# A change to a kernel

A Trainium2 kernel in raw Bass. Each change is traced through the code before it is run; then its result is given, and at the end why.

## The inputs

From the reference program:

~~~python
kernel_name = 'mk_rec_standalone_d1_rec_r8_13c186'
_drawn_inputs = setup_inputs
def setup_inputs(seed: int=0):
    np.random.seed(seed)
    _w = jnp.asarray
    def _rec_inputs():
        import jax
        import jax.numpy as jnp
        _rk = jax.random.key(seed)
        r_x = jax.random.randint(jax.random.fold_in(_rk, 1), (512, 26, 8), 0, 125000, jnp.int32)
        return r_x
    r_x = _rec_inputs()
    def _L0_rec_setup():
        import jax, jax.numpy as jnp
        import numpy as np
        V = 125000
        D = 64
        F = 26
        L = 8
        B = 512
        IN_DIM = F * D
        HIDDENS = (1024, 1024, 512)
        key = jax.random.key(seed)
        ks = jax.random.split(key, 4 + 4 * len(HIDDENS))
        inp = {}
        inp['x'] = jax.random.randint(ks[0], (B, F, L), 0, V, dtype=jnp.int64)
        inp['emb_table'] = jax.random.normal(ks[1], (V, D), dtype=jnp.float32) * 0.01
        ki = 2
        for i, h in enumerate(HIDDENS):
            inp[f'w1_{i}'] = jax.random.normal(ks[ki], (IN_DIM, h), dtype=jnp.float32) * 0.02
            inp[f'b1_{i}'] = jnp.zeros((h,), dtype=jnp.float32)
            inp[f'w2_{i}'] = jax.random.normal(ks[ki + 1], (h, IN_DIM), dtype=jnp.float32) * 0.02
            inp[f'b2_{i}'] = jnp.zeros((IN_DIM,), dtype=jnp.float32)
            ki += 2
        inp['lin_w'] = jax.random.normal(ks[ki], (IN_DIM, 1), dtype=jnp.float32) * 0.02
        inp['lin_b'] = jnp.zeros((1,), dtype=jnp.float32)
        return inp
    _L0_rec_all = _L0_rec_setup()
    _L0_rec_in = {k: v for k, v in _L0_rec_all.items() if k in ('emb_table', 'w1_0', 'b1_0', 'w2_0', 'b2_0', 'w1_1', 'b1_1', 'w2_1', 'b2_1', 'w1_2', 'b1_2', 'w2_2', 'b2_2', 'lin_w', 'lin_b')}
    del _L0_rec_all
    return {'r_x': r_x, 'L0_rec_emb_table': _L0_rec_in['emb_table'], 'L0_rec_w1_0': _L0_rec_in['w1_0'], 'L0_rec_b1_0': _L0_rec_in['b1_0'], 'L0_rec_w2_0': _L0_rec_in['w2_0'], 'L0_rec_b2_0': _L0_rec_in['b2_0'], 'L0_rec_w1_1': _L0_rec_in['w1_1'], 'L0_rec_b1_1': _L0_rec_in['b1_1'], 'L0_rec_w2_1': _L0_rec_in['w2_1'], 'L0_rec_b2_1': _L0_rec_in['b2_1'], 'L0_rec_w1_2': _L0_rec_in['w1_2'], 'L0_rec_b1_2': _L0_rec_in['b1_2'], 'L0_rec_w2_2': _L0_rec_in['w2_2'], 'L0_rec_b2_2': _L0_rec_in['b2_2'], 'L0_rec_lin_w': _L0_rec_in['lin_w'], 'L0_rec_lin_b': _L0_rec_in['lin_b']}
def setup_inputs(seed=0):
    import zlib
    import numpy as np
    out = dict(_drawn_inputs(seed))
    spreads = {'L0_rec_b1_0': (0.0, 0.8),
     'L0_rec_b2_0': (0.0, 0.429),
     'L0_rec_b1_1': (0.0, 0.8),
     'L0_rec_b2_1': (0.0, 0.8),
     'L0_rec_b1_2': (0.0, 2.0),
     'L0_rec_b2_2': (0.0, 2.0)}
    factors = {'L0_rec_emb_table': 8.0,
     'L0_rec_w1_0': 8.0,
     'L0_rec_w2_0': 8.0,
     'L0_rec_w1_1': 8.0,
     'L0_rec_w1_2': 6.874,
     'L0_rec_w2_2': 3.453}
    for name, (base, spread) in spreads.items():
        noise = np.random.default_rng([zlib.crc32(name.encode()), seed]).standard_normal(out[name].shape)
        drawn = base * np.exp(spread * noise) if base else spread * noise
        out[name] = jnp.asarray(drawn.astype(out[name].dtype))
    for name, factor in factors.items():
        out[name] = (out[name] * factor).astype(out[name].dtype)
    return out
~~~

## The kernel

This version passes the check below.

~~~python
from contextlib import ExitStack
import concourse.bass as bass
from concourse import mybir
F32 = mybir.dt.float32
I32 = mybir.dt.int32
ALU = mybir.AluOpType
ACT = mybir.ActivationFunctionType
AX = mybir.AxisListType
P = 128
BATCH, FIELDS, LOOKUPS, DIM = 512, 26, 8, 64
IN_DIM = FIELDS * DIM
HIDDENS = (1024, 1024, 512)
LAYERS = len(HIDDENS)
FC = IN_DIM // P
FPC = P // DIM
HC = [h // P for h in HIDDENS]
QUADS = 4
QCHUNKS = FC // QUADS
REST = P // QUADS
QUAD = QCHUNKS * P + REST
TILES = [32, 128, 128, 128, 64, 32]
LAST = len(TILES) - 1
FIRST_ROW = [sum(TILES[:t]) for t in range(len(TILES))]
ASIDE = {(128, 64): [1, 2, 2, 2, 2], (64, 32): [1, 2, 3, 2, 2]}
REDUCED = {(32, 128): [0, 1, 1, 0], (128, 128): [0, 2, 2, 1], (128, 64): [1, 4, 4, 1], (64, 32): [1, 5, 4, 1]}
REDUCED_IN = [REDUCED[pair] for pair in zip(TILES, TILES[1:])] + [[0] * 4]
REDUCED_BEFORE = [0] + [sum(r) for r in REDUCED_IN[:-1]]
BAG_UNITS = [4, 4, 4, 1]
RING, LAST_RING = 64, 32
AREA = 16
LOADED_FIRST = 2 * FPC * LOOKUPS
SLOTS = 7
HEAD = 2
class Block:
    def __init__(self, first, width, base, chunks):
        self.first, self.width, self.base, self.chunks = first, width, base, chunks
class Tile:
    def __init__(self, t):
        self.t, self.m = t, TILES[t]
        self.side = P // self.m
        self.small = self.side > 1
        self.lookups = LOOKUPS // self.side
        self.columns = FPC * self.lookups
        self.last = t == LAST
        self.aside = sum(ASIDE.get((TILES[t - 1], self.m), [])) if t else 0
        self.bag_units = [1] * FC if self.small else BAG_UNITS
    def h_blocks(self, n):
        share = HIDDENS[n] // self.side
        if self.small and n == 0:
            return [Block(0, share, 0, share // P)]
        width = max(P, share // 2)
        return [Block(at, width, at // P, width // P) for at in range(0, share, width)]
    def f_blocks(self):
        quads = QUADS // self.side
        if quads > 1:
            return [Block(s * QUAD, QUAD, s * QCHUNKS, QCHUNKS) for s in range(quads)]
        return [Block(0, 2 * P, 0, 2), Block(2 * P, QUAD - 2 * P, 2, 1)]
    def rests(self):
        quads = QUADS // self.side
        return [(j, s * QUAD + QCHUNKS * P) for j in range(self.side) for s in range(quads)]
    def order(self, blocks, chunks):
        share = chunks // self.side
        return [(j * share + block.base + i, u) for u, block in enumerate(blocks)
                for j in range(self.side) for i in range(block.chunks)]
    def h_order(self, n):
        return self.order(self.h_blocks(n), HC[n])
    def f_order(self):
        return self.order(self.f_blocks(), FC - 1) + [(FC - 1, len(self.f_blocks()))]
    def bag_order(self):
        return list(enumerate(u for u, count in enumerate(self.bag_units) for _ in range(count)))
    def blocks_of(self, p):
        return self.f_blocks() if p % 2 else self.h_blocks(p // 2)
    def order_of(self, p):
        if p % 2:
            return self.h_order(p // 2)
        return self.f_order() if p else self.bag_order()
    def bankwise(self, p):
        if p % 2:
            return HC[p // 2] // 2 if self.side == 4 else 4
        return {1: 3, 2: 1, 4: 4 if p else 1}[self.side]
    def head(self, p):
        return HEAD if p and len(self.blocks_of(p - 1)) > 1 else 0
    def steps(self, p):
        count, blocks = len(self.order_of(p)), len(self.blocks_of(p))
        begin, head, whole = (0 if p else self.aside), self.head(p), count - self.bankwise(p)
        return ([(at, 0) for at in range(begin, head)]
                + [(at, s) for at in range(begin, whole) for s in range(1 if at < head else 0, blocks)]
                + [(at, s) for s in range(blocks) for at in range(max(begin, whole), count) if s or at >= head])
    def turns_at(self, p):
        whole = len(self.order_of(p)) - self.bankwise(p)
        return self.steps(p).index((whole + (self.bankwise(p) - 1) // 2, 1)) if len(self.blocks_of(p)) > 1 else None
    def aside_at(self, p):
        counts = [] if self.last or not ALL[self.t + 1].aside else ASIDE[self.m, TILES[self.t + 1]]
        if not p or not counts or not counts[p - 1]:
            return {}, {}
        done, count = sum(counts[:p - 1]), counts[p - 1]
        begin, end = self.head(p), len(self.steps(p)) - 2
        if p % 2 == 0:
            units = [u for _, u in self.order_of(p)]
            begin = self.steps(p).index((units.index(1), 0))
        if self.turns_at(p) is not None:
            end = min(end, self.turns_at(p))
        turned = {begin + (end - begin) * i // count: done + i for i in range(count)}
        multiplied = {begin + (end - begin) * (2 * i + 1) // (2 * count) + 1: done + i for i in range(count)}
        return turned, multiplied
ALL = [Tile(t) for t in range(len(TILES))]
def units_before(t, p=0):
    def of(tile, q):
        return len(tile.blocks_of(q)) + q % 2
    return sum(of(tile, q) for tile in ALL[:t] for q in range(2 * LAYERS)) + sum(of(ALL[t], q) for q in range(p))
def features_before(t, n=0):
    return sum(LAYERS * (len(tile.f_blocks()) + 1) for tile in ALL[:t]) + n * (len(ALL[t].f_blocks()) + 1)
def banks_before(t, p=0):
    return (sum(len(tile.blocks_of(q)) for tile in ALL[:t] for q in range(2 * LAYERS))
            + sum(len(ALL[t].blocks_of(q)) for q in range(p)))
def bag_units_before(t):
    return sum(len(tile.bag_units) for tile in ALL[:t])
class Chunk:
    def __init__(self, t, k, begin, index):
        self.t, self.k, self.begin, self.index = t, k, begin, index
        self.columns = ALL[t].columns
        self.after = 0
def lay_out_chunks():
    chunks, held, at = [], [0] * RING, 0
    index = 0
    for tile in ALL:
        if tile.last:
            at = 0
        for k in range(FC):
            limit = LAST_RING if tile.last else RING
            if at + tile.columns > limit:
                at = 0
            chunk = Chunk(tile.t, k, at, index)
            chunk.after = max(held[at:at + tile.columns])
            for c in range(at, at + tile.columns):
                held[c] = len(chunks) + 1
            chunks.append(chunk)
            at += tile.columns
            index += tile.columns
    return chunks, held
CHUNKS, HELD = lay_out_chunks()
COLUMNS = sum(c.columns for c in CHUNKS)
LANDINGS = 20
def landed(at):
    return sum(16 * CHUNKS[i].columns for i in range(at % LANDINGS, at + 1, LANDINGS))
def lay_out_slabs():
    uses = []
    for tile in ALL:
        for p in range(2 * LAYERS):
            order, last = tile.order_of(p), len(tile.blocks_of(p)) - 1
            multiplied = tile.aside_at(p)[1]
            for i, (at, s) in enumerate(tile.steps(p)):
                if p % 2 == 0 and s == last:
                    uses.append((tile.t, p // 2, order[at][0]))
                if i in multiplied:
                    uses.append((tile.t + 1, 0, multiplied[i]))
    return uses
USES = lay_out_slabs()
USE = {use: i for i, use in enumerate(USES)}
def lay_out_homes():
    areas = [SLOTS + a for a in range(RING // AREA)]
    w2 = SLOTS + len(areas)
    inner = USE[LAST, 1, ALL[LAST].f_order()[0][0]]
    ring = [(inner + i) % SLOTS for i in range(SLOTS)]
    ends = areas[LAST_RING // AREA:] + ring + areas[:LAST_RING // AREA]
    ends += [w2 + i for i in range(len(USES) - inner - len(ends))]
    return [i % SLOTS for i in range(inner)] + ends
HOMES = lay_out_homes()
def loads(i):
    return HOMES[:i + 1].count(HOMES[i])
def used_before(i):
    return max([at + 1 for at in range(i) if HOMES[at] == HOMES[i]], default=0)
IDENT, HALVES, QUARTERS = 0, P, P + P // 2
CONSTS = P + P // 2 + P // 4
B1 = [0, HC[0], HC[0] + HC[1]]
B2 = [sum(HC) + FC * n for n in range(3)]
LIN_W = sum(HC) + 3 * FC
PARAMS = LIN_W + FC
BIAS_ROWS = 2 * LAYERS * QUADS
def of_block(ap, tile, block):
    return ap.rearrange("p (j c) b -> p c j b", j=tile.side)[:, block.base:block.base + block.chunks]
def by_side(ap, tile, block):
    return ap[:, 0:block.chunks * P].rearrange("p (i j b) -> p i j b", i=block.chunks, j=tile.side)
def recommender(nc, idx_d, table_d, consts_d, params_d, biases_d, lin_b_d, w1_d, w2_d, out_d):
    with ExitStack() as ctx:
        def sb(name, shape, dt=F32):
            return ctx.enter_context(nc.sbuf_tensor(name, shape, dt))
        def sem(name):
            return ctx.enter_context(nc.semaphore(name))
        idx_all = sb("idx_all", [P, COLUMNS], I32)
        rows = sb("rows", [P, RING * DIM])
        bags = sb("bags", [P, FC, P])
        feats = [sb("feat0", [P, FC, P]), sb("feat1", [P, FC, P // 2])]
        hidden = sb("hidden", [P, max(HC), P])
        by_batch = sb("by_batch", [P, QUADS * QUAD])
        consts = sb("consts", [P, CONSTS])
        params = sb("params", [P, PARAMS])
        biases = sb("biases", [BIAS_ROWS, QUAD])
        lin_b = sb("lin_b", [1, 1])
        y = sb("y", [1, P])
        slots = [sb(f"slot{i}", [P, max(HIDDENS)]) for i in range(SLOTS)]
        w2 = [sb(f"w2_{n}_sb", [P, HC[n], IN_DIM]) for n in range(3)]
        ident = consts[:, IDENT:IDENT + P]
        sums = {2: consts[:, HALVES:HALVES + P // 2], 4: consts[:, QUARTERS:QUARTERS + P // 4]}
        places = []
        for tile in ALL:
            places.append(1 - places[-1] if tile.aside else 0)
        def feat_of(tile):
            return feats[places[tile.t]][:, :, 0:tile.m]
        def slab_at(slot, width):
            if slot < SLOTS:
                return slots[slot][:, 0:width]
            area = slot - SLOTS
            if area < RING // AREA:
                return rows[:, area * AREA * DIM:area * AREA * DIM + width]
            at = area - RING // AREA
            if at < 2:
                return w2[0][:, at, 0:width]
            at -= 2
            return w2[0][:, 2 + at // 3, at % 3 * 512:at % 3 * 512 + width]
        def bank(name):
            return ctx.enter_context(nc.psum_tensor(name, [P, 512], F32))
        acc = [bank(f"acc{i}") for i in range(QUADS)]
        first_acc = bank("first_acc")
        turned = [bank(f"turned{i}") for i in range(2)]
        lin_ps = bank("lin_ps")
        def sum_of(tile, p, s):
            return first_acc if tile.small and p == 0 else acc[s]
        def bag_bank(tile, u):
            return lin_ps if u < tile.aside else turned[u % 2]
        first_idx_in = sem("first_idx_in")
        idx_in = sem("idx_in")
        small_in = sem("small_in")
        w2_in = [sem(f"w2_{n}_in") for n in range(3)]
        slab_in = {slot: sem(f"slab_in{slot}") for slot in sorted(set(HOMES))}
        slabs_used = sem("slabs_used")
        rows_in = [sem(f"rows_in{i}") for i in range(LANDINGS)]
        rows_added = sem("rows_added")
        bags_turned = sem("bags_turned")
        bags_copied = sem("bags_copied")
        bank_done = sem("bank_done")
        bank_copied = sem("bank_copied")
        unit_turned = sem("unit_turned")
        unit_added = sem("unit_added")
        unit_ready = sem("unit_ready")
        lin_done = sem("lin_done")
        y_ready = sem("y_ready")
        stored = sem("stored")
        block = ctx.enter_context(nc.Block())
        @block.sync
        def _(sp):
            sp.dma_start(idx_all[:, 0:LOADED_FIRST], idx_d[:, 0:LOADED_FIRST]).then_inc(first_idx_in, 16)
            sp.dma_start(idx_all[:, LOADED_FIRST:], idx_d[:, LOADED_FIRST:]).then_inc(idx_in, 16)
            sp.dma_start(consts[:, :], consts_d).then_inc(small_in, 16)
            sp.dma_start(params[:, :], params_d).then_inc(small_in, 16)
            sp.dma_start(biases[:, :], biases_d).then_inc(small_in, 16)
            sp.dma_start(lin_b[:, :], lin_b_d).then_inc(small_in, 16)
            for i, (t, n, k) in enumerate(USES):
                slot, before = HOMES[i], used_before(i)
                if before:
                    sp.wait_ge(slabs_used, before)
                if SLOTS <= slot < SLOTS + RING // AREA:
                    area = (slot - SLOTS) * AREA
                    sp.wait_ge(rows_added, max(HELD[area:area + AREA]))
                elif slot >= SLOTS + RING // AREA and not before:
                    sp.wait_ge(bank_done, banks_before(LAST, 2))
                sp.dma_start(slab_at(slot, HIDDENS[n]), w1_d[n][k * P:(k + 1) * P, :]).then_inc(slab_in[slot], 16)
            sp.wait_ge(y_ready, len(TILES))
            sp.dma_start(out_d[:, FIRST_ROW[LAST]:BATCH], y[:, 0:TILES[LAST]]).then_inc(stored, 16)
            sp.wait_ge(stored, 16 * len(TILES))
        @block.gpsimd
        def _(pool):
            pool.wait_ge(first_idx_in, 16)
            for at, chunk in enumerate(CHUNKS):
                if chunk.index <= LOADED_FIRST < chunk.index + chunk.columns:
                    pool.wait_ge(idx_in, 16)
                if chunk.after:
                    pool.wait_ge(rows_added, chunk.after)
                for g in range(chunk.columns):
                    nc.gpsimd.indirect_dma_start(
                        rows[:, (chunk.begin + g) * DIM:(chunk.begin + g + 1) * DIM], None, table_d,
                        bass.IndirectOffsetOnAxis(ap=idx_all[:, chunk.index + g:chunk.index + g + 1], axis=0),
                    ).then_inc(rows_in[at % LANDINGS], 16)
        @block.vector
        def _(dve):
            def add_rows(t, k):
                at = t * FC + k
                chunk = CHUNKS[at]
                dve.wait_ge(rows_in[at % LANDINGS], landed(at))
                if t and k == 0:
                    dve.wait_ge(bags_turned, bag_units_before(t))
                gathered = rows[:, chunk.begin * DIM:(chunk.begin + chunk.columns) * DIM]
                nc.vector.tensor_reduce(
                    bags[:, k, :].rearrange("p (f d) -> p f d", f=FPC),
                    gathered.rearrange("p (f l d) -> p f d l", f=FPC, d=DIM),
                    AX.X, ALU.add).then_inc(rows_added, 1)
            def add_features(u, features, turned_ap):
                dve.wait_ge(unit_turned, u + 1)
                nc.vector.tensor_tensor(features, turned_ap, features, ALU.add).then_inc(unit_added, 1)
            for tile in ALL:
                t, m, feat = tile.t, tile.m, feat_of(tile)
                for k in range(REDUCED_BEFORE[t], FC):
                    add_rows(t, k)
                done = 0
                for n in range(LAYERS + 1):
                    for _ in range(REDUCED_IN[t][n]):
                        add_rows(t + 1, done)
                        done += 1
                    if n < LAYERS:
                        u = units_before(t, 2 * n + 1)
                        for b in tile.f_blocks():
                            add_features(u, of_block(feat[:, 0:FC - 1], tile, b), by_side(turned[u % 2], tile, b))
                            u += 1
                        add_features(u, feat[:, FC - 1], turned[u % 2][:, 0:m])
        @block.scalar
        def _(act):
            for n in range(LAYERS):
                act.dma_start(w2[n][:, :, :], w2_d[n].rearrange("(k p) n -> p k n", p=P)).then_inc(w2_in[n], 16)
            def copy_bags(tile, u):
                begin, count = sum(tile.bag_units[:u]), tile.bag_units[u]
                act.wait_ge(bags_turned, bag_units_before(tile.t) + u + 1)
                nc.scalar.activation(feat_of(tile)[:, begin:begin + count],
                                     bag_bank(tile, u)[:, 0:count * tile.m].rearrange("p (k b) -> p k b", k=count),
                                     ACT.Copy).then_inc(bags_copied, 1)
            def copy_bank(tile, p, s):
                b = tile.blocks_of(p)[s]
                act.wait_ge(bank_done, banks_before(tile.t, p) + s + 1)
                nc.scalar.activation(by_batch[:, b.first:b.first + b.width], sum_of(tile, p, s)[:, 0:b.width],
                                     ACT.Copy).then_inc(bank_copied, 1)
            def rectify_hidden(tile, n, s):
                b, u = tile.h_blocks(n)[s], units_before(tile.t, 2 * n) + s
                act.wait_ge(unit_turned, u + 1)
                if tile.small:
                    last = nc.scalar.activation(of_block(hidden[:, 0:HC[n], 0:tile.m], tile, b),
                                                by_side(turned[u % 2], tile, b), ACT.Relu)
                else:
                    for i in range(b.chunks):
                        at = B1[n] + b.base + i
                        last = nc.scalar.activation(hidden[:, b.base + i, :], turned[u % 2][:, i * P:(i + 1) * P],
                                                    ACT.Relu, bias=params[:, at:at + 1])
                last.then_inc(unit_ready, 1)
            def rectify_features(tile, n, s):
                feat, blocks = feat_of(tile), tile.f_blocks()
                act.wait_ge(unit_added, features_before(tile.t, n) + s + 1)
                if tile.small and s < len(blocks):
                    features = of_block(feat[:, 0:FC - 1], tile, blocks[s])
                    last = nc.scalar.activation(features, features, ACT.Relu)
                elif tile.small:
                    last = nc.scalar.activation(feat[:, FC - 1], feat[:, FC - 1], ACT.Relu)
                else:
                    for k in range(blocks[s].base, blocks[s].base + blocks[s].chunks) if s < len(blocks) else [FC - 1]:
                        last = nc.scalar.activation(feat[:, k], feat[:, k], ACT.Relu,
                                                    bias=params[:, B2[n] + k:B2[n] + k + 1])
                last.then_inc(unit_ready, 1)
            act.wait_ge(small_in, 64)
            for tile in ALL:
                t, m = tile.t, tile.m
                for u in range(tile.aside, len(tile.bag_units)):
                    copy_bags(tile, u)
                for p in range(2 * LAYERS):
                    n, blocks = p // 2, tile.blocks_of(p)
                    for k in sorted(tile.aside_at(p)[0].values()):
                        copy_bags(ALL[t + 1], k)
                    copy_first = tile.last and p == 2 * LAYERS - 1
                    for s in range(len(blocks) + 1):
                        if copy_first and s < len(blocks):
                            copy_bank(tile, p, s)
                        if s and p % 2:
                            rectify_features(tile, n, s - 1)
                        elif s:
                            rectify_hidden(tile, n, s - 1)
                        if not copy_first and s < len(blocks):
                            copy_bank(tile, p, s)
                    if p % 2:
                        rectify_features(tile, n, len(blocks))
                if t:
                    act.wait_ge(stored, 16 * t)
                act.wait_ge(lin_done, t + 1)
                nc.scalar.activation(y[:, 0:m], lin_ps[0:1, 0:m], ACT.Sigmoid,
                                     bias=lin_b[0:1, 0:1]).then_inc(y_ready, 1)
                if not tile.last:
                    act.wait_ge(y_ready, t + 1)
                    act.dma_start(out_d[:, FIRST_ROW[t]:FIRST_ROW[t] + m], y[:, 0:m]).then_inc(stored, 16)
        @block.tensor
        def _(pe):
            def turn_bags(tile, u):
                begin, count, m = sum(tile.bag_units[:u]), tile.bag_units[u], tile.m
                unit = bag_units_before(tile.t) + u
                pe.wait_ge(rows_added, tile.t * FC + begin + count)
                if u >= 2:
                    pe.wait_ge(bags_copied, unit - 1)
                for i in range(count):
                    out, bag = bag_bank(tile, u)[:, i * m:(i + 1) * m], bags[:, begin + i, :]
                    if tile.small:
                        last = nc.tensor.matmul(out, bag, sums[tile.side], start=True, stop=True)
                    else:
                        last = nc.tensor.transpose(out, bag, ident)
                last.then_inc(bags_turned, 1)
            def turn(tile, p, s):
                b, u = tile.blocks_of(p)[s], units_before(tile.t, p) + s
                pe.wait_ge(bank_copied, banks_before(tile.t, p) + s + 1)
                if u >= 2:
                    pe.wait_ge(unit_ready, u - 1)
                for i in range(b.chunks):
                    at = b.first + i * P
                    last = nc.tensor.transpose(turned[u % 2][:, i * P:(i + 1) * P], by_batch[:, at:at + P], ident)
                last.then_inc(unit_turned, 1)
            def turn_rest(tile, p):
                m, u = tile.m, units_before(tile.t, p) + len(tile.blocks_of(p))
                pe.wait_ge(unit_ready, u - 1)
                for q, (j, rest) in enumerate(tile.rests()):
                    last = nc.tensor.matmul(turned[u % 2][q * REST:(q + 1) * REST, 0:m], by_batch[:, rest:rest + REST],
                                            ident[:, j * m:(j + 1) * m], start=True, stop=True)
                last.then_inc(unit_turned, 1)
            def add_bias(tile, p, s):
                n, b, m = p // 2, tile.blocks_of(p)[s], tile.m
                quad = QUAD if p % 2 else HIDDENS[n] // QUADS
                for j in range(tile.side):
                    at = j * QUADS // tile.side * quad + b.first
                    for column in range(0, b.width, quad):
                        row = (0 if p % 2 else LAYERS * QUADS) + n * QUADS + (at + column) // quad
                        width, first = min(b.width, quad), (at + column) % quad
                        last = nc.tensor.matmul(sum_of(tile, p, s)[j * m:(j + 1) * m, column:column + width],
                                                ident[0:BIAS_ROWS, row:row + 1].to_broadcast([BIAS_ROWS, m]),
                                                biases[:, first:first + width], start=column == 0, stop=False)
                return last
            def first_step(tile, k, stop):
                use, share = USE[tile.t, 0, k], HIDDENS[0] // tile.side
                slab = slab_at(HOMES[use], HIDDENS[0])
                pe.wait_ge(bags_copied, bag_units_before(tile.t) + k + 1)
                pe.wait_ge(slab_in[HOMES[use]], 16 * loads(use))
                for j in range(tile.side):
                    last = nc.tensor.matmul(first_acc[j * tile.m:(j + 1) * tile.m, 0:share], feat_of(tile)[:, k],
                                            slab[:, j * share:(j + 1) * share], start=False, stop=stop)
                return last
            def product(tile, p):
                t, m, n, side = tile.t, tile.m, p // 2, tile.side
                order, blocks, steps = tile.order_of(p), tile.blocks_of(p), tile.steps(p)
                head, turns_at = tile.head(p), tile.turns_at(p)
                turned_at, multiplied_at = tile.aside_at(p)
                source = hidden[:, :, 0:m] if p % 2 else feat_of(tile)
                share = (IN_DIM if p % 2 else HIDDENS[n]) // side
                before, ends = len(blocks) - 1, len(order) - 1
                def arrive(at):
                    k, unit = order[at]
                    if at == 0 or unit != order[at - 1][1]:
                        if p == 0:
                            if tile.last or unit == 0:
                                turn_bags(tile, unit)
                            if not tile.last and unit + 1 < len(tile.bag_units):
                                turn_bags(tile, unit + 1)
                            pe.wait_ge(bags_copied, bag_units_before(t) + unit + 1)
                        else:
                            if p % 2 == 0 and unit == 1:
                                turn_rest(tile, p - 1)
                            pe.wait_ge(unit_ready, units_before(t, p - 1) + unit + 1)
                    if p % 2 == 0:
                        use = USE[t, n, k]
                        pe.wait_ge(slab_in[HOMES[use]], 16 * loads(use))
                def step(at, s):
                    k = order[at][0]
                    weights = w2[n][:, k, :] if p % 2 else slab_at(HOMES[USE[t, n, k]], HIDDENS[n])
                    for j in range(side):
                        column = j * share + blocks[s].first
                        last = nc.tensor.matmul(acc[s][j * m:(j + 1) * m, 0:blocks[s].width], source[:, k],
                                                weights[:, column:column + blocks[s].width],
                                                start=at == 0 and not tile.small, stop=at == ends)
                        if p % 2 and at == s == j == 0 and not tile.small:
                            last.then_inc(slabs_used, 1)
                    return last
                if tile.small and head:
                    begun = add_bias(tile, p, 0)
                    if p % 2:
                        begun.then_inc(slabs_used, 1)
                for i, (at, s) in enumerate(steps):
                    if i == head:
                        if p:
                            turn(tile, p - 1, len(tile.blocks_of(p - 1)) - 1)
                        if tile.small:
                            for later in range(1 if head else 0, len(blocks)):
                                begun = add_bias(tile, p, later)
                                if p % 2 and later == 0:
                                    begun.then_inc(slabs_used, 1)
                    if s == 0:
                        arrive(at)
                    last = step(at, s)
                    if at == ends:
                        last.then_inc(bank_done, 1)
                    elif p % 2 == 0 and s == before:
                        last.then_inc(slabs_used, 1)
                    if i in multiplied_at:
                        first_step(ALL[t + 1], multiplied_at[i], False).then_inc(slabs_used, 1)
                    if i in turned_at:
                        turn_aside(ALL[t + 1], turned_at[i])
                    if i == turns_at:
                        turn(tile, p, 0)
                    elif turns_at is not None and s > 1 and at - (len(order) - tile.bankwise(p)) == (
                            tile.bankwise(p) - 1) // 2:
                        turn(tile, p, s - 1)
            def turn_aside(tile, k):
                if k == 0:
                    pe.wait_ge(y_ready, tile.t - 1)
                    add_bias(tile, 0, 0)
                turn_bags(tile, k)
            def first_product(tile):
                if not tile.aside:
                    add_bias(tile, 0, 0)
                for k in range(tile.aside, FC):
                    if k in (tile.aside, FC - 1):
                        turn_bags(tile, k)
                    if k + 1 < FC - 1:
                        turn_bags(tile, k + 1)
                    last = first_step(tile, k, k == FC - 1)
                    last.then_inc(*((slabs_used, 1) if k < FC - 1 else (bank_done, 1)))
            pe.wait_ge(small_in, 64)
            for n in range(LAYERS):
                pe.wait_ge(w2_in[n], 16)
            for tile in ALL:
                t, m = tile.t, tile.m
                for p in range(2 * LAYERS):
                    if tile.small and p == 0:
                        first_product(tile)
                    else:
                        product(tile, p)
                blocks = tile.f_blocks()
                turn(tile, 2 * LAYERS - 1, len(blocks) - 1)
                if t:
                    pe.wait_ge(y_ready, t)
                for at, (k, unit) in enumerate(tile.f_order()):
                    if unit == 1 and tile.f_order()[at - 1][1] == 0:
                        turn_rest(tile, 2 * LAYERS - 1)
                    pe.wait_ge(unit_ready, units_before(t, 2 * LAYERS - 1) + unit + 1)
                    last = nc.tensor.matmul(lin_ps[0:1, 0:m], params[:, LIN_W + k:LIN_W + k + 1], feat_of(tile)[:, k],
                                            start=at == 0, stop=at == FC - 1)
                last.then_inc(lin_done, 1)
def kernel(**inputs):
    import numpy as np
    import concourse.bacc as bacc
    from concourse.bass_utils import run_bass_kernel_spmd
    def given(name):
        return np.ascontiguousarray(inputs["L0_rec_" + name])
    x = np.asarray(inputs["r_x"])
    def by_partition(tile):
        part = x[FIRST_ROW[tile.t]:FIRST_ROW[tile.t] + tile.m]
        part = part.reshape(tile.m, FIELDS, tile.side, tile.lookups).transpose(2, 0, 1, 3)
        return part.reshape(P, FIELDS * tile.lookups)
    idx = np.ascontiguousarray(np.concatenate([by_partition(tile) for tile in ALL], axis=1))
    consts = np.zeros((P, CONSTS), np.float32)
    consts[:, IDENT:IDENT + P] = np.eye(P)
    consts[:, HALVES:HALVES + P // 2] = np.tile(np.eye(P // 2), (2, 1))
    consts[:, QUARTERS:QUARTERS + P // 4] = np.tile(np.eye(P // 4), (4, 1))
    def on_partitions(a):
        return a.reshape(-1, P).T
    params = np.ascontiguousarray(np.concatenate(
        [on_partitions(given(f"b1_{n}")) for n in range(3)] + [on_partitions(given(f"b2_{n}")) for n in range(3)]
        + [on_partitions(given("lin_w"))], axis=1))
    def quads(w):
        rows = w.shape[0]
        whole = w[:, :QUADS * QCHUNKS * P].reshape(rows, QUADS, QCHUNKS * P)
        rest = w[:, QUADS * QCHUNKS * P:].reshape(rows, QUADS, REST)
        return np.ascontiguousarray(np.concatenate([whole, rest], axis=2).reshape(rows, IN_DIM))
    biases = np.zeros((BIAS_ROWS, QUAD), np.float32)
    for n in range(3):
        biases[n * QUADS:(n + 1) * QUADS] = quads(given(f"b2_{n}").reshape(1, IN_DIM)).reshape(QUADS, QUAD)
        row = (LAYERS + n) * QUADS
        biases[row:row + QUADS, 0:HIDDENS[n] // QUADS] = given(f"b1_{n}").reshape(QUADS, HIDDENS[n] // QUADS)
    arrays = {"idx": idx, "table": given("emb_table"), "consts_in": consts, "params_in": params, "biases_in": biases,
              "lin_b_in": given("lin_b").reshape(1, 1)}
    for n in range(3):
        arrays[f"w1_{n}"] = given(f"w1_{n}")
        arrays[f"w2_{n}"] = quads(given(f"w2_{n}"))
    nc = bacc.Bacc("TRN2", target_bir_lowering=False, num_devices=1)
    d = {name: nc.dram_tensor(name, a.shape, mybir.dt.from_np(a.dtype), kind="ExternalInput").ap()
         for name, a in arrays.items()}
    out = nc.dram_tensor("out", (1, BATCH), F32, kind="ExternalOutput").ap()
    recommender(nc, d["idx"], d["table"], d["consts_in"], d["params_in"], d["biases_in"], d["lin_b_in"],
                [d[f"w1_{n}"] for n in range(3)], [d[f"w2_{n}"] for n in range(3)], out)
    r = run_bass_kernel_spmd(nc, [arrays], core_ids=[0])
    return r.results[0]["out"].reshape(BATCH, 1)
~~~

## The check

Each version is built for the chip and then run in the instruction-level simulator with its race detector on. The run must end, and the outputs must be finite and agree with the reference within bounds. A version can fail by a data race, a semaphore race, a deadlock, NaN or inf, wrong values, a read of memory that it has not written, or a refusal by the build. The simulator fills memory that was never written with NaN and refuses most reads of bytes that still belong to an earlier tile.

## Change 1, to the kernel above

~~~diff
--- before.py
+++ after.py
@@ -18,11 +18,12 @@
 QCHUNKS = FC // QUADS
 REST = P // QUADS
 QUAD = QCHUNKS * P + REST
-TILES = [32, 128, 128, 128, 64, 32]
+TILES = [128, 128, 64, 64, 32, 32, 32, 32]
 LAST = len(TILES) - 1
 FIRST_ROW = [sum(TILES[:t]) for t in range(len(TILES))]
-ASIDE = {(128, 64): [1, 2, 2, 2, 2], (64, 32): [1, 2, 3, 2, 2]}
-REDUCED = {(32, 128): [0, 1, 1, 0], (128, 128): [0, 2, 2, 1], (128, 64): [1, 4, 4, 1], (64, 32): [1, 5, 4, 1]}
+ASIDE = {(128, 64): [1, 2, 2, 2, 2], (64, 64): [1, 1, 2, 1, 2], (64, 32): [1, 3, 3, 2, 2], (32, 32): [1, 2, 2, 2, 1]}
+REDUCED = {(128, 128): [0, 2, 2, 1], (128, 64): [1, 4, 4, 1], (64, 64): [1, 3, 3, 1], (64, 32): [1, 6, 4, 1],
+           (32, 32): [1, 4, 3, 1]}
 REDUCED_IN = [REDUCED[pair] for pair in zip(TILES, TILES[1:])] + [[0] * 4]
 REDUCED_BEFORE = [0] + [sum(r) for r in REDUCED_IN[:-1]]
 BAG_UNITS = [4, 4, 4, 1]
@@ -176,7 +177,7 @@
 B2 = [sum(HC) + FC * n for n in range(3)]
 LIN_W = sum(HC) + 3 * FC
 PARAMS = LIN_W + FC
-BIAS_ROWS = 2 * LAYERS * QUADS
+BIAS_ROWS = LAYERS * QUADS
 def of_block(ap, tile, block):
     return ap.rearrange("p (j c) b -> p c j b", j=tile.side)[:, block.base:block.base + block.chunks]
 def by_side(ap, tile, block):
@@ -195,7 +196,7 @@
         by_batch = sb("by_batch", [P, QUADS * QUAD])
         consts = sb("consts", [P, CONSTS])
         params = sb("params", [P, PARAMS])
-        biases = sb("biases", [BIAS_ROWS, QUAD])
+        biases = sb("biases", [BIAS_ROWS, max(HIDDENS) // QUADS])
         lin_b = sb("lin_b", [1, 1])
         y = sb("y", [1, P])
         slots = [sb(f"slot{i}", [P, max(HIDDENS)]) for i in range(SLOTS)]
@@ -243,6 +244,7 @@
         unit_turned = sem("unit_turned")
         unit_added = sem("unit_added")
         unit_ready = sem("unit_ready")
+        residual_ready = sem("residual_ready")
         lin_done = sem("lin_done")
         y_ready = sem("y_ready")
         stored = sem("stored")
@@ -297,6 +299,7 @@
             def add_features(u, features, turned_ap):
                 dve.wait_ge(unit_turned, u + 1)
                 nc.vector.tensor_tensor(features, turned_ap, features, ALU.add).then_inc(unit_added, 1)
+            dve.wait_ge(small_in, 64)
             for tile in ALL:
                 t, m, feat = tile.t, tile.m, feat_of(tile)
                 for k in range(REDUCED_BEFORE[t], FC):
@@ -306,6 +309,11 @@
                     for _ in range(REDUCED_IN[t][n]):
                         add_rows(t + 1, done)
                         done += 1
+                    if n < LAYERS and tile.last:
+                        dve.wait_ge(bank_done, banks_before(t, 2 * n + 1))
+                        bias = params[:, B2[n]:B2[n] + FC].unsqueeze(2).to_broadcast([P, FC, m])
+                        nc.vector.tensor_tensor(feat, feat, bias, ALU.add).then_inc(residual_ready, 1)
+                        dve.wait_ge(residual_ready, n + 1)
                     if n < LAYERS:
                         u = units_before(t, 2 * n + 1)
                         for b in tile.f_blocks():
@@ -330,27 +338,28 @@
             def rectify_hidden(tile, n, s):
                 b, u = tile.h_blocks(n)[s], units_before(tile.t, 2 * n) + s
                 act.wait_ge(unit_turned, u + 1)
-                if tile.small:
+                if tile.last:
                     last = nc.scalar.activation(of_block(hidden[:, 0:HC[n], 0:tile.m], tile, b),
                                                 by_side(turned[u % 2], tile, b), ACT.Relu)
                 else:
-                    for i in range(b.chunks):
-                        at = B1[n] + b.base + i
-                        last = nc.scalar.activation(hidden[:, b.base + i, :], turned[u % 2][:, i * P:(i + 1) * P],
-                                                    ACT.Relu, bias=params[:, at:at + 1])
+                    for i, (k, _) in enumerate(tile.order([b], HC[n])):
+                        column = (i % b.chunks * tile.side + i // b.chunks) * tile.m
+                        last = nc.scalar.activation(hidden[:, k, 0:tile.m], turned[u % 2][:, column:column + tile.m],
+                                                    ACT.Relu, bias=params[:, B1[n] + k:B1[n] + k + 1])
                 last.then_inc(unit_ready, 1)
             def rectify_features(tile, n, s):
                 feat, blocks = feat_of(tile), tile.f_blocks()
                 act.wait_ge(unit_added, features_before(tile.t, n) + s + 1)
-                if tile.small and s < len(blocks):
+                if tile.last and s < len(blocks):
                     features = of_block(feat[:, 0:FC - 1], tile, blocks[s])
                     last = nc.scalar.activation(features, features, ACT.Relu)
-                elif tile.small:
+                elif tile.last:
                     last = nc.scalar.activation(feat[:, FC - 1], feat[:, FC - 1], ACT.Relu)
                 else:
-                    for k in range(blocks[s].base, blocks[s].base + blocks[s].chunks) if s < len(blocks) else [FC - 1]:
-                        last = nc.scalar.activation(feat[:, k], feat[:, k], ACT.Relu,
-                                                    bias=params[:, B2[n] + k:B2[n] + k + 1])
+                    for k, unit in tile.f_order():
+                        if unit == s:
+                            last = nc.scalar.activation(feat[:, k], feat[:, k], ACT.Relu,
+                                                        bias=params[:, B2[n] + k:B2[n] + k + 1])
                 last.then_inc(unit_ready, 1)
             act.wait_ge(small_in, 64)
             for tile in ALL:
@@ -412,18 +421,13 @@
                     last = nc.tensor.matmul(turned[u % 2][q * REST:(q + 1) * REST, 0:m], by_batch[:, rest:rest + REST],
                                             ident[:, j * m:(j + 1) * m], start=True, stop=True)
                 last.then_inc(unit_turned, 1)
-            def add_bias(tile, p, s):
-                n, b, m = p // 2, tile.blocks_of(p)[s], tile.m
-                quad = QUAD if p % 2 else HIDDENS[n] // QUADS
+            def add_bias(tile, n, s):
+                b, m, quad = tile.h_blocks(n)[s], tile.m, HIDDENS[n] // QUADS
                 for j in range(tile.side):
-                    at = j * QUADS // tile.side * quad + b.first
-                    for column in range(0, b.width, quad):
-                        row = (0 if p % 2 else LAYERS * QUADS) + n * QUADS + (at + column) // quad
-                        width, first = min(b.width, quad), (at + column) % quad
-                        last = nc.tensor.matmul(sum_of(tile, p, s)[j * m:(j + 1) * m, column:column + width],
-                                                ident[0:BIAS_ROWS, row:row + 1].to_broadcast([BIAS_ROWS, m]),
-                                                biases[:, first:first + width], start=column == 0, stop=False)
-                return last
+                    row = n * QUADS + j
+                    nc.tensor.matmul(sum_of(tile, 2 * n, s)[j * m:(j + 1) * m, 0:b.width],
+                                     ident[0:BIAS_ROWS, row:row + 1].to_broadcast([BIAS_ROWS, m]),
+                                     biases[:, b.first:b.first + b.width], start=True, stop=False)
             def first_step(tile, k, stop):
                 use, share = USE[tile.t, 0, k], HIDDENS[0] // tile.side
                 slab = slab_at(HOMES[use], HIDDENS[0])
@@ -431,7 +435,8 @@
                 pe.wait_ge(slab_in[HOMES[use]], 16 * loads(use))
                 for j in range(tile.side):
                     last = nc.tensor.matmul(first_acc[j * tile.m:(j + 1) * tile.m, 0:share], feat_of(tile)[:, k],
-                                            slab[:, j * share:(j + 1) * share], start=False, stop=stop)
+                                            slab[:, j * share:(j + 1) * share],
+                                            start=k == 0 and not tile.last, stop=stop)
                 return last
             def product(tile, p):
                 t, m, n, side = tile.t, tile.m, p // 2, tile.side
@@ -441,6 +446,7 @@
                 source = hidden[:, :, 0:m] if p % 2 else feat_of(tile)
                 share = (IN_DIM if p % 2 else HIDDENS[n]) // side
                 before, ends = len(blocks) - 1, len(order) - 1
+                biased = tile.last and p % 2 == 0
                 def arrive(at):
                     k, unit = order[at]
                     if at == 0 or unit != order[at - 1][1]:
@@ -464,23 +470,19 @@
                         column = j * share + blocks[s].first
                         last = nc.tensor.matmul(acc[s][j * m:(j + 1) * m, 0:blocks[s].width], source[:, k],
                                                 weights[:, column:column + blocks[s].width],
-                                                start=at == 0 and not tile.small, stop=at == ends)
-                        if p % 2 and at == s == j == 0 and not tile.small:
+                                                start=at == 0 and not biased, stop=at == ends)
+                        if p % 2 and at == s == j == 0:
                             last.then_inc(slabs_used, 1)
                     return last
-                if tile.small and head:
-                    begun = add_bias(tile, p, 0)
-                    if p % 2:
-                        begun.then_inc(slabs_used, 1)
+                if biased and head:
+                    add_bias(tile, n, 0)
                 for i, (at, s) in enumerate(steps):
                     if i == head:
                         if p:
                             turn(tile, p - 1, len(tile.blocks_of(p - 1)) - 1)
-                        if tile.small:
+                        if biased:
                             for later in range(1 if head else 0, len(blocks)):
-                                begun = add_bias(tile, p, later)
-                                if p % 2 and later == 0:
-                                    begun.then_inc(slabs_used, 1)
+                                add_bias(tile, n, later)
                     if s == 0:
                         arrive(at)
                     last = step(at, s)
@@ -500,10 +502,11 @@
             def turn_aside(tile, k):
                 if k == 0:
                     pe.wait_ge(y_ready, tile.t - 1)
-                    add_bias(tile, 0, 0)
+                    if tile.last:
+                        add_bias(tile, 0, 0)
                 turn_bags(tile, k)
             def first_product(tile):
-                if not tile.aside:
+                if tile.last and not tile.aside:
                     add_bias(tile, 0, 0)
                 for k in range(tile.aside, FC):
                     if k in (tile.aside, FC - 1):
@@ -559,11 +562,9 @@
         whole = w[:, :QUADS * QCHUNKS * P].reshape(rows, QUADS, QCHUNKS * P)
         rest = w[:, QUADS * QCHUNKS * P:].reshape(rows, QUADS, REST)
         return np.ascontiguousarray(np.concatenate([whole, rest], axis=2).reshape(rows, IN_DIM))
-    biases = np.zeros((BIAS_ROWS, QUAD), np.float32)
+    biases = np.zeros((BIAS_ROWS, max(HIDDENS) // QUADS), np.float32)
     for n in range(3):
-        biases[n * QUADS:(n + 1) * QUADS] = quads(given(f"b2_{n}").reshape(1, IN_DIM)).reshape(QUADS, QUAD)
-        row = (LAYERS + n) * QUADS
-        biases[row:row + QUADS, 0:HIDDENS[n] // QUADS] = given(f"b1_{n}").reshape(QUADS, HIDDENS[n] // QUADS)
+        biases[n * QUADS:(n + 1) * QUADS, 0:HIDDENS[n] // QUADS] = given(f"b1_{n}").reshape(QUADS, -1)
     arrays = {"idx": idx, "table": given("emb_table"), "consts_in": consts, "params_in": params, "biases_in": biases,
               "lin_b_in": given("lin_b").reshape(1, 1)}
     for n in range(3):
~~~

### Trace

1. The diff in order.
 - `TILES` becomes eight tiles. `ASIDE` and `REDUCED` gain (64,64) and (32,32) and change (64,32).
 - `BIAS_ROWS` drops to 12, and `biases` to 256 columns.
 - New semaphore `residual_ready`. DVE waits on `small_in`, and in the last tile adds b2 onto `feat`.
 - ACT applies per-chunk biases in every tile but the last.
 - `add_bias` serves only the last tile's hidden products. `first_step` and `step` take over `start`, and `slabs_used` moves to the first matmul of every odd product.
 - The host packing of `biases` changes.

2. Shapes. 128+128+64·2+32·4 = 512 rows. Index columns are 13·(16·2+8·2+4·4) = 832, as before, and `biases` shrinks. The first chunks start at index 0, 16 and 32; the one at 32 meets `chunk.index <= LOADED_FIRST < ...` and waits for `idx_in`. `places` is 0,0,1,0,1,0,1,0, so no 128-row tile uses the 64-wide `feat1`.

3. Can DVE and PE block each other over bags? DVE reduces group n before the features of p=2n+1, so asides of p=1 must fit R0, p=2,3 must fit R0+R1, and p=4,5 must fit R0+R1+R2.
 - (64,64): asides cumulate 1,2,4,5,7 against 1,4,7.
 - (64,32): 1,4,7,9,11 against 1,7,11.
 - (32,32): 1,3,5,7,8 against 1,5,8.
 - (128,64): 1,3,5,7,9 against 1,5,9.
 
 All fit, two of the rows exactly. The last `REDUCED` term comes after every feature add. No cycle.

4. Every aside bag lands in `lin_ps`, yet `turn_bags` waits only for `unit - 1`. Can bag k overwrite bag k-1 before ACT copies it? Only `first_step(k-1)` between them, with its `bags_copied` wait, closes that. In one step the multiplication precedes the turn.
 - 64 rows, p=2: 26 steps, begin 12, end 24. Count 3 turns at 12,16,20 and multiplies at 15,19,23.
 - 64 rows, p=3: begin 2, end 13. Count 3 turns at 2,5,9, multiplies at 4,8,12.
 - 64 rows, p=5: 8 steps, begin 2, end 5. Turns 2,3; multiplies 3,5.
 - 32 rows, p=2: begin 16, end 23. Turns 16,19; multiplies 18,22.
 - 32 rows, p=4: one block, 13 steps, begin 8, end 11. Turns 8,9; multiplies 9,11.
 - 32 rows, p=5: begin 0, end 6. Turn 0, multiply 4.
 
 Each pair alternates, and the last multiplication precedes the next product, so `lin_ps` is clear there too.

5. Does ACT reach those copies? It copies all asides of p after finishing units of p-1 and before `copy_bank(tile, p, 0)`. Asides begin at `head`, after the last turn of p-1, or at unit 1 after `turn_rest`; all turns precede `turns_at`. At step 5 of the 64-row p=5, the multiplication precedes `turn`. Closed.

6. Are the row semaphores safe when chunk at and at+20 share one? Sixty-four columns hold at most 16 four-column chunks. Tile starts in the ring are 0,16,32,32,... by running: after t0 16, t1 32, t2 8, t3 48, t4 36, t5 24, t6 12. Chunk 91, the last tile's first, restarts at 0 where chunk 88 sits, so it waits for `rows_added` 89. DVE adds in order, so chunks 0 to 88 are consumed by then. Never 20 apart unconsumed.

7. Slabs. In the 32-row p=2 the final run needs the slab of at=12 at step 21, before at=9 is freed. USES ends at7, at8, mult 18, at9, mult 22, at10, at11, at12; at12 takes at7's slot, already freed. After `inner` there are still 26 uses: 2 areas, 7 slots, 2 areas, 15 places in `w2[0]`, the first two of those being the last 1024-wide slabs. The rest are 512 wide, to row 6, column 1536 of 1664. The count for an even product's last slab comes with `at == s == j == 0` of the odd product, exactly once, since `steps` visits (0,0) once. The old `add_bias` increments are gone together. PE completes matmuls in order, as the Trainium skill's TensorE page states.

8. Do the new `start` flags clear another group? `start=at == 0` fires once per side j. With m=64 the outputs cover quadrants 0-1 and 2-3; with m=32, one each. The Trainium skill's PSUM page limits the clearing to the bank and the quadrants written. Blocks use separate `acc[s]` banks. `first_acc` starts at k=0, and its aside steps at p=1 follow `turn(tile, 0, 0)`, which waited for ACT's copy. In the last tile `turn_aside` at k=0 runs `add_bias` first, since aside is 8, and later starts are false. For p=2 both blocks are biased, for p=4 the one block. For head steps, `acc[0]` was copied before `turn(p-1, 0)`. Closed.

9. Bias addressing. Rows `n*4+j`, with side 4 and share `HIDDENS[n]/4`; widths 256, 128+128, 128 stay inside 256 columns. In `rectify_hidden`, list index j·chunks+i gives column (i·side+j)·m and chunk j·share+base+i, which is what the transposed batch block holds; at side 1 it is i·128. `f_order` gives natural chunks for `B2[n]+k`, the rest being 12 on unit len(blocks). Values agree.

10. The DVE residual add. Who else touches `feat`? `bank_done` at `banks_before(t, 2n+1)` means PE has read all of it in p=2n, and PE had waited for ACT's copies or rectifies. DVE then waits for its own `residual_ready` n+1 before the feature add reads the result. ACT's next access waits for `unit_added`. PE needs nothing more from DVE before that bank: all the last tile's rows are reduced and the earlier layers' feature adds are made first, and no next tile exists. `params` is covered by `small_in`. The operands are SBUF [128,13,32], starting at partition 0, with a zero-step last dimension on the bias; legal in form.

11. Tile 0 is now 128 rows, where `turn` has u=0,1 and no `unit_ready` wait. Are bags 2 and 3 still in `turned`? Step (12,0) arrives at unit 3 and waits for its copy before `turns_at` at (11,1), and bag copies are in order. Closed. In `first_product`, asides 9, 7, 11, 8 leave turns covering every bag to 12 once; aside 11 turns 11, then 12.

12. `feat` reuse: t3 writes `feat0` after bags turned during t2, behind t1's final PE reads. Stores wait on `stored` 16·t. No fault found. The riskiest access is the reuse of `lin_ps` by bags in the short p=4 and p=5 products, closed by the `bags_copied` wait in `first_step`. Some doubt remains over the builder's handling of `unsqueeze(2).to_broadcast`. The forecast is a pass.

Verdict before the run: it passes the check (chance of passing: 86 in 100).

### Result

The version passed the check. It also gave the right result on a Trainium2 chip.

## Why change 1 passed

A near version failed with a data race:

~~~text
RaceCondition: Single-core race (core 0)
READ(feat0) without proper synchronization with prior op WRITE(feat0) which is DVE instruction #180, but this READ is only synchronized with DVE instructions through #179.
Prior Instruction I-3647 : DVE TensorTensor wait:S[bank_done]>=89 out=[dt.float32@feat0_set:[[1664, 128], [128, 13], [1, 32]]] in=[dt.float32@feat0_set:[[1664, 128], [128, 13], [1, 32]], dt.float32@params_set+20:[[72, 128], [1, 13], [0, 32]]] op=AluOpType.add 
[cut]
~~~

From that version to this one:

~~~diff
--- before.py
+++ after.py
@@ -245,4 +245,5 @@
         unit_added = sem("unit_added")
         unit_ready = sem("unit_ready")
+        residual_ready = sem("residual_ready")
         lin_done = sem("lin_done")
         y_ready = sem("y_ready")
@@ -312,5 +313,6 @@
                         dve.wait_ge(bank_done, banks_before(t, 2 * n + 1))
                         bias = params[:, B2[n]:B2[n] + FC].unsqueeze(2).to_broadcast([P, FC, m])
-                        nc.vector.tensor_tensor(feat, feat, bias, ALU.add)
+                        nc.vector.tensor_tensor(feat, feat, bias, ALU.add).then_inc(residual_ready, 1)
+                        dve.wait_ge(residual_ready, n + 1)
                     if n < LAYERS:
                         u = units_before(t, 2 * n + 1)
~~~

The weak place is the new in-place add in the last tile, `nc.vector.tensor_tensor(feat, feat, bias, ALU.add)`. The feature adds that follow on the same engine read `feat`. The first one's `dve.wait_ge(unit_turned, u + 1)` waits for PE's turn, which does not depend on the bias add.

This version keeps it right with `.then_inc(residual_ready, 1)` and `dve.wait_ge(residual_ready, n + 1)`. Only this add increments the semaphore, once per layer.

The near version lacks both. Its message names the write as a DVE TensorTensor with `bank_done` >= 89. That is `banks_before(LAST, 1)`: 2·18 + 2·11 + 3·10 = 88, plus 1, so layer 0. Before it DVE runs 104 row reductions and 30 + 18 + 27 = 75 feature adds, 179 in all. The bias add is #180, and the read is synchronized only through #179. The reader is cut from the message; it is likely the first `add_features`.

The deciding rule is in the message and agrees with the Trainium skill's VectorE page: queue order and the DRAIN do not make a same-engine read-after-write safe.

The other side is held by the `bank_done` wait, after PE's last read of `feat` in p=2n.

The trace in hindsight. The forecast was right. Step 10 decided it: it names the wait on `residual_ready` n+1 before the feature add reads the result.

Step 3 is false in "two of the rows exactly". All four rows meet their limits exactly after p=3 and p=5: 5 and 9 for (128,64), 4 and 7 for (64,64), 7 and 11 for (64,32), 5 and 8 for (32,32).

Step 6 is false in "Tile starts in the ring are 0,16,32,32": the fourth start is 8, as its own running positions give.

Step 12 calls the `lin_ps` reuse the riskiest access and leaves a doubt over `unsqueeze(2).to_broadcast`. The pass settles that doubt. The near run shows a failure in the residual add; `lin_ps` without its wait was not run.

To carry over. When a change adds an in-place VectorE write just before another VectorE instruction reads the same bytes, look for a wait that shows that write complete, or an explicit drain, between the two; a wait on another engine that does not depend on the write, or queue order, does not order the pair.
